# A change to a kernel

A Trainium2 kernel in raw Bass. Each change is traced through the code before it is run; then its result is given, and at the end why.

## The inputs

From the reference program:

~~~python
kernel_name = 'mk_cond_seq_d4_seqx_r4_95fc21'
~~~

The reference program's inputs, by name, type and shape:

~~~text
x: float32 [8, 512, 256]
itok_B_34_63: int32 [8]
fside_Bx16xSxS_0: float32 [8, 16, 512, 512]
itok_B_0_15: int32 [8]
condB_theta: float32 [8]
condB_phi: float32 [8]
mask_Bx1xSxS_bk0: bool [8, 1, 512, 512]
L0_cond_W_ada: float32 [256, 512]
L0_cond_b_ada: float32 [512]
L0_cond_Wq: float32 [256, 256]
L0_cond_bq: float32 [256]
L0_cond_Wk: float32 [256, 256]
L0_cond_bk: float32 [256]
L0_cond_Wv: float32 [256, 256]
L0_cond_bv: float32 [256]
L0_cond_Wo: float32 [256, 256]
L0_cond_bo: float32 [256]
L0_cond_W1: float32 [256, 1024]
L0_cond_b1: float32 [1024]
L0_cond_W2: float32 [1024, 256]
L0_cond_b2: float32 [256]
L0_cond_g2: float32 [256]
L0_cond_beta2: float32 [256]
L1_cond_down_W: float32 [64, 256]
L1_cond_down_b: float32 [64]
L1_cond_up_W: float32 [256, 64]
L1_cond_up_b: float32 [256]
L1_cond_expert_W: float32 [16, 64, 64]
L1_cond_expert_b: float32 [16, 64]
L1_cond_domain_emb: float32 [16, 64]
L1_cond_ln_gamma: float32 [256]
L1_cond_ln_beta: float32 [256]
L3_cond_down_W: float32 [64, 256]
L3_cond_down_b: float32 [64]
L3_cond_up_W: float32 [256, 64]
L3_cond_up_b: float32 [256]
L3_cond_expert_W: float32 [16, 64, 64]
L3_cond_expert_b: float32 [16, 64]
L3_cond_domain_emb: float32 [16, 64]
L3_cond_ln_gamma: float32 [256]
L3_cond_ln_beta: float32 [256]
~~~

## The kernel

This version passes the check below. Parts that the changes do not touch are left out, as marked.

~~~python
from contextlib import ExitStack
import numpy as np
import concourse.bass as bass
from concourse import mybir
F32 = mybir.dt.float32
BF16 = mybir.dt.bfloat16
F32R = mybir.dt.float32r
I32 = mybir.dt.int32
U8 = mybir.dt.uint8
ALU = mybir.AluOpType
ACT = mybir.ActivationFunctionType
P = 128
B, S, D, H, HD, F = 8, 512, 256, 16, 16, 1024
A, E = 64, 16
QT = S // P
DC = D // P
# ... lines 17 to 47 left out
AT_PARTS = TOP - 45056
AT_Q, AT_K = AT_PARTS + 12288, AT_PARTS + 28672
SHARED = [
    ("w_parts", [6, DC, D], F32R, AT_PARTS), ("w1_raw", [DC, F], F32, AT_PARTS),
    ("stack_q", [H, S], BF16, AT_Q), ("w1h", [DC, F], F32R, AT_Q),
# ... lines 53 to 59 stand in the diff
    eng.sem_inc(sem, 1)
class Count:
    def __init__(self, sem, per, ahead):
        self.sem, self.per, self.ahead = sem, per, ahead
# ... lines 64 to 67 left out
def load_layouts(d):
    v = dict(
        x=d["x"].rearrange("b (t p) d -> p b t d", p=P),
        bias=d["fside_Bx16xSxS_0"].rearrange("b h (t p) k -> p (b h) t k", p=P),
# ... lines 72 to 77 left out
def setup_programs(nc, ctx, d, v, k, bank, w_ada):
    def sb(name, shape, dt=F32):
        return ctx.enter_context(nc.sbuf_tensor(name, shape, dt))
    def sem(name):
        return ctx.enter_context(nc.semaphore(name))
# ... lines 83 to 85 left out
    tok, dom = toks[:, 0], toks[:, 1]
# ... lines 87 to 89 left out
    emb = sb("emb", [P, DC, B])
# ... lines 91 to 133 left out
        link(dve.tensor_copy(k["domf"][:, 0], dom))
        link(dve.tensor_scalar(k["domf"][:, 1], k["domf"][:, 0], 0.0, E - 1.0, ALU.max, ALU.min))
        link(dve.tensor_copy(k["domi"][:], k["domf"][:, 1]))
        link(dve.tensor_tensor(k["domf"][:, 2], k["domf"][:, 0], k["domf"][:, 1], ALU.is_equal))
        link(dve.tensor_scalar(k["domf"][:, 3], k["domf"][:, 2], -1.0, 1.0, ALU.mult, ALU.add))
# ... lines 139 to 206 left out
def attention_block(nc, d, v, k, x1_dram, pieces_dram):
    with ExitStack() as ctx:
        def sb(name, shape, dt=F32):
            return ctx.enter_context(nc.sbuf_tensor(name, shape, dt))
        def ps(name):
            return ctx.enter_context(nc.psum_tensor(name, [P, 512], F32))
        def sem(name):
            return ctx.enter_context(nc.semaphore(name))
# ... lines 215 to 224 left out
        proj = sb("proj", [P, 2, S])
# ... lines 226 to 228 left out
        vst = sb("vst", [P, QT, D])
# ... lines 230 to 232 left out
        bias = k["big"]
        prob = sb("prob", [P, NT, S])
        nmax = sb("nmax", [P, NT])
        pt = sb("pt", [P, G + 1, QT, S])
        osb = sb("osb", [P, S])
        rsum = sb("rsum", [P, QT, G, 1])
# ... lines 239 to 246 stand in the diff
        spare = [ps(f"spare{i}") for i in range(2)]
# ... lines 248 to 281 left out
        pool_apart = sem("pool_apart")
# ... lines 283 to 297 left out
        first_loads = [(xin[:], v["x"][:, 0], x_in.sem)] + [(dst, src, early_in) for dst, src in early]
        first_loads += [(mraw[:], v["mask"][:, 0], mask_in.sem)] + [(dst, src, weights_in) for dst, src in later]
# ... lines 300 to 308 left out
        def read_of(use, b):
# ... lines 310 to 312 left out
            count = dict(XT=xt_done, Q=proj_done, K=proj_done, V=vst_done, O=normed, C=cont_done, W=x1_done)[what]
            if what in "QK":
                i = 2 * i + "QK".index(what)
            return count.sem, count.at(b - back, i + 1)
        @block.sync
        def _(sp):
            setup["load"](sp)
            for m, (dst, src, arrived) in enumerate(first_loads):
                sp.dma_start(dst, src).then_inc(arrived, 16)
# ... lines 322 to 358 left out
            def store_first_pieces(qk):
                for i, n in enumerate((3, 3, 2)):
                    sp.wait_ge(piece_made, 3 * qk + i + 1)
                    to = slice(3 * i, 3 * i + n) if qk == 0 else slice(i, NP8, 3)
                    sp.dma_start(pieces_dram[qk, 0, to].rearrange("i p t -> p i t"),
                                 pieces[:, qk, i:i + 1].to_broadcast([P, n, S])).then_inc(pieces_out[0][qk].sem, 16)
# ... lines 365 to 368 left out
            def store_x1(b):
                sp.wait_ge(x1_done.sem, x1_done.at(b, DC))
                apart(sp, sp_apart)
                sp.dma_start(x1_dram[bass.ds(b, 1)].rearrange("o p c t -> (o p) c t"), x1[:]
                             ).then_inc(x1_out.sem, 16)
# ... lines 374 to 381 stand in the diff
                for h in range(H):
# ... lines 383 to 390 left out
                    if last and h == HEADS_OF_LOADS["first"]:
                        sp.wait_ge(cut_done.sem, cut_done.at(B - 2, 4))
                        sp.wait_ge(x1_out.sem, x1_out.at(0, 16))
                        sp.dma_start(proj[:], x1_dram[0]).then_inc(k["first_in"], 16)
# ... lines 395 to 411 left out
            for heads, arrived in ((slice(0, FIRST_HEADS), first_heads_in), (slice(FIRST_HEADS, HC), stack_in[0].sem)):
# ... lines 413 to 429 left out
        def _(pe):
            ident = k["ident"]
# ... lines 432 to 644 left out
            def normalise(b, banks=None):
                dve.wait_ge(std_done.sem, std_done.at(b, 1))
                link(dve.reciprocal(rstd[:], std[:]))
                for t in range(QT):
                    last = dve.tensor_scalar(xin[:, t], xin[:, t] if banks is None else first_tile(banks, t), mv[:, t, 0:1], rstd[:, t:t + 1],
                                             ALU.subtract, ALU.mult)
                last.then_inc(xhat_done.sem, 1)
# ... lines 652 to 750 left out
            dve.tensor_copy(ident_bf[:], k["ident"][:]).then_inc(ident_bf_made, 1)
# ... lines 752 to 860 left out
        def _(pool):
# ... lines 862 to 867 left out
            def cut(b, u):
# ... lines 869 to 872 left out
                high, mid, low = (pieces[:, qk, i, :] for i in range(3))
# ... lines 874 to 878 left out
                pool.tensor_tensor(low, rest[:], mid, ALU.subtract).then_inc(cut_done.sem, 1)
# ... lines 880 to 891 left out
            def early_mask_term(b, t, first=False):
                if t == 0:
                    pool.wait_ge(mask_in.sem, mask_in.at(b, 16))
                if not first:
                    pool.wait_ge(scored.sem, scored.at(b, QT * (EARLY_HEADS - 1) + t + 1))
                    if t == 0:
                        pool.wait_ge(masked.sem, masked.at(b, sum(h < EARLY_HEADS for h in POOL_HEADS)))
# ... lines 899 to 921 left out
            def split_first_layer(step):
# ... lines 923 to 926 left out
                else:
                    pool.wait_ge(k["w1_made"], 1)
                    pool.tensor_tensor(w1l, w1_raw, w1h, ALU.subtract).then_inc(k["w1_made"], 1)
            def split_second_layer():
                w2_raw, _ = raw_views(k["big"])
                w2h, w2l, made = k["w2h"], k["w2l"], k["w2_made"]
                pool.wait_ge(k["w1_made"], 2)
                pool.wait_ge(k["w2_in"], 16)
                pool.tensor_copy(w2h[:], w2_raw).then_inc(made, 1)
                pool.wait_ge(scored.sem, scored.at(B - 1, STEPS))
# ... lines 937 to 976 stand in the diff
                if not first:
                    pool.wait_ge(x1_done.sem, x1_done.at(b, DC))
                apart(pool, pool_apart)
                pool.tensor_scalar(xres[:], xt[:], 1.0, 0.0, ALU.mult, ALU.add).then_inc(res_done.sem, 1)
# ... lines 981 to 1028 left out
def network_block(nc, d, v, k, x1_dram):
    with ExitStack() as ctx:
        def sb(name, shape, dt=F32):
            return ctx.enter_context(nc.sbuf_tensor(name, shape, dt))
# ... lines 1033 to 1041 stand in the diff
        x1r = sb("x1r", [P, DC, S])
        x2 = sb("x2", [P, DC, S])
        x4 = sb("x4", [P, DC, S])
        xh = sb("xh", [P, 3, QT, D])
        feat, hh, hl = k["xt"], k["xth"], k["xtl"]
        NGT = 4
        g = k["big"][:, 0]
# ... lines 1049 to 1055 stand in the diff
        mv = sb("mv3", [P, 3, QT, 2])
        std = sb("std3", [P, 3, QT])
        rstd = sb("rstd3", [P, 3, QT])
        eps = sb("eps3", [P, 1])
        bank = [ctx.enter_context(nc.psum_tensor(f"bank{i}", [P, 512], F32)) for i in range(8)]
        def count(name, per, made=0):
            return Count(sem(name), per, -made)
        def wait(eng, signal, j, n):
            value = signal.at(j, n)
            if value > 0:
                eng.wait_ge(signal.sem, value)
# ... lines 1067 to 1072 left out
        shifted = [None] + [count(f"shifted{i}", 1) for i in (1, 2)]
        rstd_done = [count(f"rstd_done{i}", 1, made=int(i == 0)) for i in range(3)]
        norm_done = [count(f"norm_done{i}", 1, made=int(i == 0)) for i in range(3)]
# ... lines 1076 to 1083 left out
        x4_done = count("x4_done", DC)
        high_done = [count(f"high_done{i}", DC) for i in range(2)]
        low_done = [count(f"low_done{i}", DC) for i in range(2)]
# ... lines 1087 to 1096 stand in the diff
        eps_set, half_set = sem("eps_set"), sem("half_set")
        minus_half = sb("minus_half3", [P, QT])
# ... lines 1099 to 1114 stand in the diff
        END_A, END_B = (6, 7), (0, 1)
        def cols(h):
            return slice(h * EH, (h + 1) * EH)
        def nth(l, h):
            return 2 * l + h + 1
        dve_apart = sem("dve_apart3")
        pool_apart = sem("pool_apart3")
        sp_apart = sem("sp_apart3")
# ... lines 1123 to 1129 stand in the diff
        def on(j, lag):
            return not isinstance(j, int) or 0 <= j - lag < B
# ... lines 1132 to 1172 left out
        def _(pe):
            ident = k["ident"]
            T_BANK = (6, 2, 4)
            def to_tokens(j, i, src, ready):
                wait(pe, ready, j, ready.per)
                if i == 0:
# ... lines 1179 to 1184 stand in the diff
                    wait(pe, x3_done[0], j + 1, DC)
# ... lines 1186 to 1191 left out
            def to_features(j, i):
                wait(pe, norm_done[i], j, 1)
# ... lines 1194 to 1200 left out
            def first_layer(j, f):
# ... lines 1202 to 1208 left out
                col = slice(f * P, (f + 1) * P)
# ... lines 1210 to 1214 left out
            def second_layer(j, n):
# ... lines 1216 to 1222 stand in the diff
                for m in range(q * size, (q + 1) * size):
                    w, f, gx = parts[m]
                    if c == 0 and w is not w2l:
# ... lines 1226 to 1231 left out
            def down(j, l, at=None):
                wait(pe, low_done[l], j, DC)
                wait(pe, high_done[l], j, DC)
                wait(pe, norm_done[0], j + (l + 2), 1)
                parts = [(w, c, x) for c in range(DC) for w, x in ((dwh, x24h), (dwh, x24l), (dwl, x24h))]
                for n, (w, c, x) in enumerate(parts):
                    last = pe.matmul(bank[6 + l if at is None else at][:, :], w[:, l, c].rearrange("p r a -> p (r a)"),
# ... lines 1239 to 1262 stand in the diff
                if on(j, 2):
                    to_tokens(j - 2, 1, x3[:, 0], x3_done[0])
                for n in range(2 * FC):
                    if on(j, 0) and n >= FC:
                        second_layer(j, n - FC)
                    elif j > 0 and on(j, 0) or j == 0 and n >= FIRST_F:
                        first_layer(j, n)
                    if n == 0 and on(j, 3):
                        to_tokens(j - 3, 2, x3[:, 1], x3_done[1])
                    if n == TOKENS_AT and on(j, -1):
                        to_tokens(j + 1, 0, x1t, x1t_in)
                    if n == TO_ROTATE_AT and on(j, 2):
# ... lines 1275 to 1286 stand in the diff
            for j in range(0, 3):
# ... lines 1288 to 1293 left out
            def last_down(l, h):
                pe.wait_ge(end_high, DC * nth(l, h))
                pe.wait_ge(end_low, DC * nth(l, h))
                high, low = (x[:, :, cols(h)] for x in end_x24[l])
                parts = [(w, c, x) for c in range(DC) for w, x in ((dwh, high), (dwh, low), (dwl, high))]
                for n, (w, c, x) in enumerate(parts):
# ... lines 1300 to 1318 stand in the diff
                if l == 0:
                    wait(pe, x2_done, z, DC)
                for t in range(ET):
                    for c in range(DC):
                        tok = h * EH + t * P
                        last = pe.transpose(bank[END_B[h]][:, t * D + c * P:t * D + (c + 1) * P],
                                            end_x3[:, l, c, tok:tok + P], ident[:])
                last.then_inc(end_tok, 1)
            def last_features(h):
                pe.wait_ge(end_norm, nth(0, h))
# ... lines 1329 to 1333 left out
            to_tokens(y - 1, 2, x3[:, 1], x3_done[1])
            to_tokens(y, 1, x3[:, 0], x3_done[0])
# ... lines 1336 to 1343 stand in the diff
            last_tokens(0, 0)
            last_tokens(0, 1)
            last_features(0)
            last_features(1)
# ... lines 1348 to 1357 stand in the diff
            last_tokens(1, 0)
            last_tokens(1, 1)
        @block.vector
        def _(dve):
# ... lines 1362 to 1392 left out
            def turned_low(j):
                for c in range(DC):
                    wait(dve, high_done[1], j, c + 1)
                    dve.tensor_tensor(x24l[:, 1, c], x4[:, c], x24h[:, 1, c], ALU.subtract
                                      ).then_inc(low_done[1].sem, 1)
            def hidden_low(j, l):
# ... lines 1399 to 1408 stand in the diff
                                         ALU.add, ALU.add).then_inc(done.sem, 1)
# ... lines 1410 to 1416 stand in the diff
                    wait(dve, x1r_in, j, 16)
                    wait(dve, x3_done[0], j - 1, DC)
                add(w2_done, j, c + 1, c, c, k["b2"], x1r, x2, x2_done)
            def tile(i, t):
                return bank[(6, 2, 4)[i] + t // 2][:, (t % 2) * D:(t % 2 + 1) * D]
            def statistics(j, i):
# ... lines 1423 to 1431 left out
                if i > 0:
                    wait(dve, stat_done[i], j, 1)
                    apart(dve, dve_apart)
                    dve.tensor_scalar(std[:, i], mv[:, i, :, 1], EPS, None, ALU.add).then_inc(shifted[i].sem, 1)
            def normalise(j, i):
                if i == 0:
                    wait(dve, std_done[i], j, 1)
                    dve.reciprocal(rstd[:, i], std[:, i]).then_inc(rstd_done[i].sem, 1)
                wait(dve, rstd_done[i], j, 1)
                if i == 2:
                    wait(dve, scaled, j - 1, 1)
                for t in range(QT):
                    last = dve.tensor_scalar(features(xh[:, i, t], i), halves(tile(i, t)), mv[:, i, t, 0:1],
                                             rstd[:, i, t:t + 1], ALU.subtract, ALU.mult)
                last.then_inc(norm_done[i].sem, 1)
            def iteration(j):
                if on(j, 2):
                    statistics(j - 2, 1)
                for n in range(2 * FC):
                    if n < FC and on(j, 0):
                        gelu_high(j, n)
                    if n == 0 and on(j, 3):
                        statistics(j - 3, 2)
                    if n == STATISTICS3_AT and on(j, -1):
                        statistics(j + 1, 0)
                    if n == 2 and on(j, 1):
                        low_part(j - 1)
                    if n == ROTATE_AT and j == 1:
                        turn_coefficients()
                    for m, i in ((3, 1), (4, 2), (NORMALISE3_AT, 0)):
                        if n == m and on(j, NORM_LAG[i]):
                            normalise(j - NORM_LAG[i], i)
                    if n == TURN_AT and on(j, 2):
# ... lines 1465 to 1476 stand in the diff
                    take_network(j, 0)
                if on(j, 2):
# ... lines 1479 to 1500 left out
            def last_low(l, h):
                src = (x2, end_x4)[l]
                for c in range(DC):
                    dve.wait_ge(end_high, DC * (nth(l, h) - 1) + c + 1)
                    high, low = (x[:, c, cols(h)] for x in end_x24[l])
                    dve.tensor_tensor(low, src[:, c, cols(h)], high, ALU.subtract).then_inc(end_low, 1)
            def last_hidden_low(l, h):
# ... lines 1508 to 1522 stand in the diff
                for t in range(ET):
                    last = dve.bn_stats(end_stats[:, l, ET * h + t], bank[END_B[h]][:, t * D:(t + 1) * D])
# ... lines 1525 to 1530 left out
            def last_normalise(l, h):
                dve.wait_ge(end_root, nth(l, h))
# ... lines 1533 to 1537 left out
            def last_output(h):
                dve.wait_ge(end_norm, nth(1, h))
# ... lines 1540 to 1542 left out
                dve.tensor_tensor(tiles, tiles, beta, ALU.add).then_inc(end_out, 1)
# ... lines 1544 to 1547 left out
            def output_before_last():
                wait(dve, norm_done[2], y, 1)
# ... lines 1550 to 1552 left out
                dve.tensor_tensor(res[:], res[:], beta, ALU.add).then_inc(out_made.sem, 1)
            statistics(y - 1, 2)
            last_low(0, 0)
            last_low(0, 1)
# ... lines 1557 to 1568 stand in the diff
            last_normalise(0, 0)
# ... lines 1570 to 1572 left out
            last_turned(1)
# ... lines 1574 to 1585 stand in the diff
            last_statistics(1, 0)
# ... lines 1587 to 1594 left out
        def _(act):
            def gelu(j, f):
# ... lines 1597 to 1604 left out
            def high_part(j):
                for c in range(DC):
                    wait(act, x2_done, j, c + 1)
                    act.copy(x24h[:, 0, c], x2[:, c]).then_inc(high_done[0].sem, 1)
            def turned_high(j):
                wait(act, down_done[1], j - 1, 1)
                for c in range(DC):
                    wait(act, x4_done, j, c + 1)
                    act.copy(x24h[:, 1, c], x4[:, c]).then_inc(high_done[1].sem, 1)
            def hidden(j, l, at=None):
                wait(act, down_done[l], j, 1)
# ... lines 1616 to 1627 stand in the diff
            def network_input(j):
# ... lines 1629 to 1641 left out
            def iteration(j):
                for n in range(2 * FC):
# ... lines 1644 to 1651 left out
                    if n == ROTATE_AT and on(j, 2):
# ... lines 1653 to 1664 stand in the diff
                iteration(j)
# ... lines 1666 to 1669 left out
            def last_high(h):
                for c in range(DC):
                    wait(act, x2_done, z, c + 1)
                    act.copy(end_x24[0][0][:, c, cols(h)], x2[:, c, cols(h)]).then_inc(end_high, 1)
            def last_rotated(h):
                for c in range(DC):
                    act.wait_ge(end_x4_done, DC * h + c + 1)
                    act.copy(end_x24[1][0][:, c, cols(h)], end_x4[:, c, cols(h)]).then_inc(end_high, 1)
            def last_hidden(l, h):
                act.wait_ge(end_down, nth(l, h))
# ... lines 1680 to 1690 stand in the diff
                    act.activation(end_feat[:, c, cols(h)], bank[END_A[h]][:, c * EH:(c + 1) * EH], ACT.Identity,
                                   bias=turn[:, 2, c, z:z + 1], scale=turn[:, 0, c, z:z + 1]).then_inc(end_feats, 1)
            def normalise_before_last():
                wait(act, stat_done[2], z, 1)
                wait(act, scaled, y - 1, 1)
                for t in range(QT):
                    last = act.activation(features(xh[:, 2, t], 2), halves(bank[4 + t // 2][:, (t % 2) * D:(t % 2 + 1) * D]), ACT.Identity,
                                          bias=std[:, 2, t:t + 1], scale=rstd[:, 2, t:t + 1])
                last.then_inc(norm_done[2].sem, 1)
            last_high(0)
# ... lines 1701 to 1708 stand in the diff
            last_rotation_input(1)
# ... lines 1710 to 1720 stand in the diff
            def gelu_low(j, f):
# ... lines 1722 to 1724 left out
                pool.tensor_tensor(gl[:, f], g[:, f % NGT], gh[:, f], ALU.subtract).then_inc(gl_done.sem, 1)
            def network_low(j):
# ... lines 1727 to 1742 stand in the diff
            def output(j):
                wait(pool, norm_done[2], j, 1)
                wait(pool, stored, j - 1, 16)
                pool.tensor_tensor(res[:], xh[:, 2], k["gamma"][:, None, :].to_broadcast([P, QT, D]), ALU.mult
                                   ).then_inc(scaled.sem, 1)
                wait(pool, scaled, j, 1)
                pool.tensor_tensor(res[:], res[:], k["beta"][:, None, :].to_broadcast([P, QT, D]), ALU.add
# ... lines 1750 to 1761 stand in the diff
                        if n == INVERSE_AT[i] and on(j, NORM_LAG[i]):
# ... lines 1763 to 1774 left out
            def last_root(l, h):
                pool.wait_ge(end_shifted, nth(l, h))
# ... lines 1777 to 1791 stand in the diff
def build(nc, d):
# ... lines 1793 to 1795 left out
    with ExitStack() as ctx:
        def sb(name, shape, dt=F32):
            return ctx.enter_context(nc.sbuf_tensor(name, shape, dt))
        k = dict(
            ident=sb("ident", [P, P]),
# ... lines 1801 to 1813 stand in the diff
            k[n] = sb(n, [P, DC, S], F32R)
        for n, shape, dt, at in SHARED:
# ... lines 1816 to 1818 left out
        at = 0
# ... lines 1820 to 1829 left out
def kernel(**inputs):
# ... lines 1831 to 1833 left out
    arrays = {}
    for name in INPUTS:
        a = np.asarray(inputs[name])
        if name.endswith("down_W") or name.endswith("up_W"):
            a = a.T
# ... lines 1839 to 1852 stand in the diff
    late = [arrays.pop("L0_cond_" + w) for w in BY_FEATURE[len(VECTORS):]]
    late += [arrays.pop("L1_cond_down_W").reshape(DC, P, A).transpose(1, 0, 2).reshape(P, -1)]
# ... lines 1855 to 1866 left out
    arrays["vecs"] = np.concatenate(
        [np.tile(angles, (P, 1)), freq.astype(np.float32).reshape(P, 1), pairs]
        + [arrays.pop("L0_cond_" + w) for w in VECTORS], 1)
    toks = [arrays.pop(n).reshape(1, 1, B) for n in ("itok_B_34_63", "itok_B_0_15")]
    arrays["toks"] = np.ascontiguousarray(np.tile(np.concatenate(toks, 1), (P, 1, 1)).astype(np.int32))
# ... lines 1872 to 1877 left out
~~~

## The check

Each version is built for the chip and then run in the instruction-level simulator with its race detector on. The run must end, and the outputs must be finite and agree with the reference within bounds. A version can fail by a data race, a semaphore race, a deadlock, NaN or inf, wrong values, a read of memory that it has not written, or a refusal by the build. The simulator fills memory that was never written with NaN and refuses most reads of bytes that still belong to an earlier tile.

## Change 1, to the kernel above

~~~diff
--- before.py
+++ after.py
@@ -53,7 +53,6 @@
     ("stack_k", [H, S], BF16, AT_K), ("w1l", [DC, F], F32R, AT_K),
     ("w2h", [FC, D], F32R, AT_PARTS), ("w2l", [FC, D], F32R, AT_K + 8192),
     ("dwh", [2, DC, 2, A], F32R, AT_PARTS + 8192), ("dwl", [2, DC, 2, A], F32R, AT_PARTS + 10240),
-    ("uwh", [2, D], F32R, AT_Q + 12288), ("uwl", [2, D], F32R, AT_Q + 14336),
 ]
 HALVES = (slice(0, A), slice(A, P))
 def apart(eng, sem):
@@ -239,8 +238,8 @@
         con = sb("con", [P, QT, D])
         cont = sb("cont", [P, DC, S])
         x1 = sb("x1", [P, DC, S])
-        wid, wsel = (t[:].rearrange("p i n -> p (i n)").rearrange("p (i b a) -> p i b a", i=2, a=A) for t in (proj, vst))
-        bsel = sb("bsel", [P, 2, B])
+        wid, wsel = (t[:].rearrange("p i n -> p (i n)").rearrange("p (b r a) -> p b r a", r=2, a=A) for t in (proj, vst))
+        bsel = sb("bsel", [P, B])
         s_bank = [ps(f"s_bank{i}") for i in range(3)]
         t_bank = [ps(f"t_bank{i}") for i in range(2)]
         o_bank = ps("o_bank")
@@ -374,8 +373,8 @@
             def load_expert(b):
                 apart(sp, sp_apart)
                 e = sp.value_load(k["domi"][0:1, bass.ds(b, 1)], min_val=0, max_val=E - 1)
-                sp.dma_start(k["expert"][:, bass.ds(b, 1)].rearrange("p o l a -> p (o l a)"),
-                             d["experts"][bass.ds(e, 1)].rearrange("e p l a -> (e p) (l a)")).then_inc(k["chosen"], 16)
+                sp.dma_start(k["expert"][:, bass.ds(b, 1)].rearrange("p o a -> p (o a)"),
+                             d["experts"][bass.ds(e, 1)].rearrange("e p a -> (e p) a")).then_inc(k["chosen"], 16)
             def iteration(b, first=False, last=False):
                 if not last and not first:
                     load_x(b)
@@ -937,40 +936,38 @@
                 pool.wait_ge(made, 1)
                 pool.tensor_tensor(w2l[:], w2_raw, w2h[:], ALU.subtract).then_inc(made, 1)
             def split_conditions():
-                dwh, dwl, uwh, uwl, made = (k[n] for n in ("dwh", "dwl", "uwh", "uwl", "w2_made"))
+                dwh, dwl, made = (k[n] for n in ("dwh", "dwl", "w2_made"))
                 pool.wait_ge(k["late_in"], 16)
                 for l in range(2):
                     for r in range(2):
                         last = pool.tensor_copy(dwh[:, l, :, r], k["down_w"][:, l])
                 last.then_inc(made, 1)
-                pool.tensor_copy(uwh[:], k["up_w"]).then_inc(made, 1)
-                pool.wait_ge(made, 4)
+                pool.wait_ge(made, 3)
                 for l in range(2):
                     for r in range(2):
                         last = pool.tensor_tensor(dwl[:, l, :, r], k["down_w"][:, l], dwh[:, l, :, r], ALU.subtract)
                 last.then_inc(made, 1)
-                pool.tensor_tensor(uwl[:], k["up_w"], uwh[:], ALU.subtract).then_inc(made, 1)
             def mix_link(n, ins):
                 ins.then_inc(k["mix_step"], 1)
                 pool.wait_ge(k["mix_step"], n)
             def mix_experts(step):
                 domf = k["domf"]
-                expert_w = k["expert_w"].rearrange("p b l a -> p l b a")
-                expert_b, domain_emb = (k["expert"][:, :, :, A + i].rearrange("p b l -> p l b") for i in range(2))
+                expert_w = k["expert_w"].rearrange("p b (r a) -> p b r a", r=2)
+                expert_b, domain_emb = (k["expert"][:, :, 2 * A + i] for i in range(2))
                 if step < 2:
                     if step == 0:
                         pool.wait_ge(spare_full[FIRST_T % 2], SpareBanks("last").full(FIRST_T, B - 1))
                     rows = HALVES[step]
-                    unit = k["ident"][rows, None, None, rows].to_broadcast([A, 2, B, A])
+                    unit = k["ident"][rows, None, None, rows].to_broadcast([A, B, 2, A])
                     mix_link(step + 1, pool.tensor_tensor(
-                        wid[rows], unit, domf[rows, None, 3, :, None].to_broadcast([A, 2, B, A]), ALU.mult))
+                        wid[rows], unit, domf[rows, 3, :, None, None].to_broadcast([A, B, 2, A]), ALU.mult))
                 elif step == 2:
                     pool.wait_ge(k["chosen"], 16 * B)
-                    mix_link(3, pool.tensor_tensor(wsel, expert_w, domf[:, None, 2, :, None].to_broadcast([P, 2, B, A]),
+                    mix_link(3, pool.tensor_tensor(wsel, expert_w, domf[:, 2, :, None, None].to_broadcast([P, B, 2, A]),
                                                    ALU.mult))
                 else:
                     mix_link(4, pool.tensor_tensor(expert_w, wsel, wid, ALU.add))
-                    mix_link(5, pool.tensor_tensor(bsel[:], expert_b, domf[:, None, 2].to_broadcast([P, 2, B]), ALU.mult))
+                    mix_link(5, pool.tensor_tensor(bsel[:], expert_b, domf[:, 2], ALU.mult))
                     pool.tensor_tensor(k["expert_b"][:], bsel[:], domain_emb, ALU.add).then_inc(k["mix_step"], 1)
             def keep_residual(b, first=False):
                 pool.wait_ge(xt_done.sem, xt_done.at(b, DC))
@@ -1033,9 +1030,9 @@
         def sem(name):
             return ctx.enter_context(nc.semaphore(name))
         w1h, w1l = k["w1h"], k["w1l"]
-        w2h, w2l, dwh, dwl, uwh, uwl = (k[n] for n in ("w2h", "w2l", "dwh", "dwl", "uwh", "uwl"))
-        ew = sb("ew", [P, 2, 2, A])
-        ewh, ewl = (sb(n, [P, 2, 2, A], F32R) for n in ("ewh", "ewl"))
+        w2h, w2l, dwh, dwl = (k[n] for n in ("w2h", "w2l", "dwh", "dwl"))
+        uwh, uwl = (sb(n, [P, 5, D], F32R) for n in ("uwh", "uwl"))
+        up_b = sb("up_b", [P, 2, DC, B])
         turn = sb("turn", [P, 3, DC, B])
         turn_part = sb("turn_part", [P, DC, B])
         _, x1t = raw_views(k["big"])
@@ -1049,7 +1046,7 @@
         gh, gl = (sb(n, [P, FC, S], F32R) for n in ("gh", "gl"))
         x24h, x24l = (sb(n, [P, 2, DC, S], F32R) for n in ("x24h", "x24l"))
         wide = sb("wide", [P, 2, S])
-        hid, exo = (sb(n, [P, 2, S], F32R) for n in ("hid", "exo"))
+        hid = sb("hid", [P, 2, S], F32R)
         x3 = k["big"][:, 1].rearrange("p (l c) s -> p l c s", l=2)
         res = nc.alloc_sbuf_tensor_at("res", [P, QT, D], F32, offset=AT_Q + 8192)
         stats = sb("stats3", [P, 3, QT, 6])
@@ -1087,10 +1084,8 @@
         down_done = [count(f"down_done{i}", 1) for i in range(2)]
         gelu_done = [count(f"gelu_done{i}", 2) for i in range(2)]
         hid_done = [count(f"hid_done{i}", 1) for i in range(2)]
-        ew_done = [count(f"ew_done{i}", 3) for i in range(2)]
-        expert_done = [count(f"expert_done{i}", 1) for i in range(2)]
-        exw_done = [count(f"exw_done{i}", 2) for i in range(2)]
-        exo_done = [count(f"exo_done{i}", 1) for i in range(2)]
+        composed, uwh_done, uwl_done = ([sem(f"{n}{i}") for i in range(2)] for n in ("composed", "uwh_done", "uwl_done"))
+        bias_composed, bias_made = sem("bias_composed"), sem("bias_made")
         up_done = [count(f"up_done{i}", 1) for i in range(2)]
         x3_done = [count(f"x3_done{i}", DC) for i in range(2)]
         scaled, out_made = count("scaled", 1), count("out_made", 1)
@@ -1099,16 +1094,16 @@
         w2_in = k["w2_in"]
         EH, ET = S // 2, QT // 2
         end_x24 = [(x24h[:, 0], x24l[:, 0]), (gh[:, 0:DC], gh[:, DC:2 * DC])]
-        end_hid, end_exo, end_wide = (hid[:, 0], gl[:, 0]), (exo[:, 0], gl[:, 1]), (wide[:, 0], g[:, 2])
+        end_hid, end_wide = (hid[:, 0], gl[:, 0]), (wide[:, 0], g[:, 2])
         end_feat, end_x4 = g[:, 0:DC], k["big"][:, 2, 0:DC]
         end_x3 = k["big"][:, 3].rearrange("p (l c) s -> p l c s", l=2)
         end_xh = (xh[:, 0], k["big"][:, 2, DC:2 * DC].rearrange("p i (u d) -> p (i u) d", d=D))
         end_res = x3[:, 0].rearrange("p c (u d) -> p (c u) d", d=D)
         end_stats, end_mv = sb("end_stats", [P, 2, QT, 6]), sb("end_mv", [P, 2, QT, 2])
         end_std, end_rstd = sb("end_std", [P, 2, QT]), sb("end_rstd", [P, 2, QT])
-        end_high, end_low, end_down, end_gelu, end_hidden, end_expert, end_wided, end_exod, end_up, end_sum, end_tok, \
+        end_high, end_low, end_down, end_gelu, end_hidden, end_up, end_sum, end_tok, \
             end_shifted, end_root, end_norm = (sem("end_" + n) for n in (
-                "high", "low", "down", "gelu", "hidden", "expert", "wided", "exod", "up", "sum", "tok", "shifted", "root",
+                "high", "low", "down", "gelu", "hidden", "up", "sum", "tok", "shifted", "root",
                 "norm"))
         end_back, end_feats, end_x4_done, end_out, end_stored, end_step = (
             sem("end_" + n) for n in ("back", "feats", "x4", "out", "stored", "step"))
@@ -1123,7 +1118,8 @@
         assert nc.sbuf_bytes_remaining >= TOP - AT_PARTS
         block = ctx.enter_context(nc.Block())
         TOKENS_AT, STATISTICS3_AT, NORMALISE3_AT, DEVIATION3_AT, INPUT_AT = 3, 5, 7, 8, 10
-        TO_ROTATE_AT, ROTATE_AT, DOWN_AT, EXPERT_AT, UP_AT = 7, 9, 11, 13, 14
+        TO_ROTATE_AT, ROTATE_AT, COMPOSE_AT, DOWN_AT, UP_AT = 7, 9, 10, 11, 13
+        LAST_COMPOSE_AT = 12
         TURN_AT = 8
         NORM_LAG = (-1, 2, 3)
         INVERSE_AT = (None, 1, 2)
@@ -1179,6 +1175,9 @@
                     wait(pe, x3_done[1], j - 4, DC)
                 elif i == 1:
                     wait(pe, feat_done[0], j + 2, DC)
+                    if j == B - 2:
+                        for l in range(2):
+                            pe.wait_ge(uwl_done[l], B - l)
                 elif j == B - 2:
                     wait(pe, norm_done[2], j - 1, 1)
                 else:
@@ -1216,7 +1215,7 @@
                 c, q = n // 4, n % 4
                 parts = [(w, f, gh) for f in range(FC) for w in (w2h, w2l)] + [(w2h, f, gl) for f in range(FC)]
                 if c == q == 0 and isinstance(j, int) and j == 0:
-                    pe.wait_ge(k["w2_made"], 6)
+                    pe.wait_ge(k["w2_made"], 4)
                 if q == 0:
                     wait(pe, g_done, j, FC - 1 + c)
                 size = len(parts) // 4
@@ -1239,24 +1238,27 @@
                                      x[:, l, c, :],
                                      start=(n == 0), stop=(n == len(parts) - 1))
                 last.then_inc(down_done[l].sem, 1)
-            def expert(j, l, at=None):
+            def compose_biases():
+                pe.wait_ge(k["mix_step"], 6)
+                for l in range(2):
+                    for c in range(DC):
+                        last = pe.matmul(bank[4 + l][:, D + c * B:D + (c + 1) * B],
+                                         k["up_w"][HALVES[l], l, c * P:(c + 1) * P], k["expert_b"][HALVES[l]],
+                                         start=True, stop=True)
+                    last.then_inc(bias_composed, 1)
+            def compose(places):
+                for at, col, j, l in places:
+                    pe.matmul(bank[at][:, col * D:(col + 1) * D], k["expert_w"][HALVES[l], j], k["up_w"][HALVES[l], l],
+                              start=True, stop=True).then_inc(composed[l], 1)
+            def up(j, l, at=None):
+                at, u = ((4, 6)[l], l) if at is None else (at, 3)
                 wait(pe, hid_done[l], j, 1)
-                wait(pe, ew_done[l], j, 3)
-                for n, w in enumerate((ewh, ewl)):
-                    last = pe.matmul(bank[6 + l if at is None else at][:, :], w[:, l].rearrange("p r a -> p (r a)"),
-                                     hid[:, l, :],
-                                     start=(n == 0), stop=(n == 1))
-                last.then_inc(expert_done[l].sem, 1)
-            def up(j, l, at=None):
-                at = (4, 6)[l] if at is None else at
-                wait(pe, exo_done[l], j, 1)
+                pe.wait_ge(uwl_done[l], j + 1)
                 if l == 0:
                     wait(pe, norm_done[2], j - 2, 1)
-                elif at is None:
-                    wait(pe, exo_done[0], j + 1, 1)
                 for c in range(DC):
                     for n, w in enumerate((uwh, uwl)):
-                        last = pe.matmul(bank[at + c][:, :], w[:, l, c * P:(c + 1) * P], exo[:, l, :],
+                        last = pe.matmul(bank[at + c][:, :], w[:, u, c * P:(c + 1) * P], hid[:, l, :],
                                          start=(n == 0), stop=(n == 1))
                 last.then_inc(up_done[l].sem, 1)
             def iteration(j):
@@ -1275,12 +1277,17 @@
                         to_features(j - 2, 1)
                     if n == INPUT_AT and on(j, -1):
                         to_features(j + 1, 0)
+                    if n == COMPOSE_AT and on(j, 1):
+                        if j == 1:
+                            compose_biases()
+                        wait(pe, norm_done[2], j - 3, 1)
+                        compose([(4 + l, 0, j - (1 + l), l) for l in range(2) if on(j, 1 + l)])
+                    if n == LAST_COMPOSE_AT and j == B - 1:
+                        compose([(2, 0, j, 0), (3, 0, j - 1, 1), (3, 1, j, 1)])
                     for l in range(2):
                         if on(j, 1 + l):
                             if n == DOWN_AT:
                                 down(j - (1 + l), l)
-                            if n == EXPERT_AT:
-                                expert(j - (1 + l), l)
                             if n == UP_AT + l:
                                 up(j - (1 + l), l)
             pe.wait_ge(k["w1_made"], 2)
@@ -1300,19 +1307,13 @@
                     last = pe.matmul(bank[END_A[h]][:, 0:EH], w[:, l, c].rearrange("p r a -> p (r a)"), x[:, c],
                                      start=(n == 0), stop=(n == len(parts) - 1))
                 last.then_inc(end_down, 1)
-            def last_expert(l, h):
+            def last_up(l, h):
                 pe.wait_ge(end_hidden, nth(l, h))
-                wait(pe, ew_done[l], z, 3)
-                for n, w in enumerate((ewh, ewl)):
-                    last = pe.matmul(bank[END_A[h]][:, 0:EH], w[:, l].rearrange("p r a -> p (r a)"), end_hid[l][:, cols(h)],
-                                     start=(n == 0), stop=(n == 1))
-                last.then_inc(end_expert, 1)
-            def last_up(l, h):
-                pe.wait_ge(end_exod, nth(l, h))
+                pe.wait_ge(uwl_done[l], z + 1 - l)
                 for c in range(DC):
                     for n, w in enumerate((uwh, uwl)):
-                        last = pe.matmul(bank[END_A[h]][:, c * EH:(c + 1) * EH], w[:, l, c * P:(c + 1) * P],
-                                         end_exo[l][:, cols(h)], start=(n == 0), stop=(n == 1))
+                        last = pe.matmul(bank[END_A[h]][:, c * EH:(c + 1) * EH], w[:, (2, 4)[l], c * P:(c + 1) * P],
+                                         end_hid[l][:, cols(h)], start=(n == 0), stop=(n == 1))
                 last.then_inc(end_up, 1)
             def last_tokens(l, h):
                 pe.wait_ge(end_sum, DC * nth(l, h))
@@ -1336,8 +1337,6 @@
             keep_busy(pe, bank[6], busy, 14)
             last_down(0, 0)
             last_down(0, 1)
-            last_expert(0, 0)
-            last_expert(0, 1)
             last_up(0, 0)
             last_up(0, 1)
             to_features(y, 1)
@@ -1348,10 +1347,7 @@
             down(y, 1, at=2)
             last_down(1, 0)
             last_down(1, 1)
-            expert(y, 1, at=2)
             up(y, 1, at=2)
-            last_expert(1, 0)
-            last_expert(1, 1)
             to_tokens(y, 2, x3[:, 1], x3_done[1])
             last_up(1, 0)
             last_up(1, 1)
@@ -1399,10 +1395,19 @@
                 wait(dve, gelu_done[l], j, 2)
                 dve.tensor_tensor(hid[A:P, l], wide[A:P, l], hid[A:P, l], ALU.subtract
                                   ).then_inc(hid_done[l].sem, 1)
-            def expert_low(j, l):
-                wait(dve, exw_done[l], j, 2)
-                dve.tensor_tensor(exo[A:P, l], wide[A:P, l], exo[A:P, l], ALU.subtract
-                                  ).then_inc(exo_done[l].sem, 1)
+            def up_biases():
+                dve.wait_ge(bias_composed, 2)
+                for l in range(2):
+                    for c in range(DC):
+                        last = dve.tensor_scalar(up_b[:, l, c], bank[4 + l][:, D + c * B:D + (c + 1) * B],
+                                                 k["up_b"][:, l, c:c + 1], None, ALU.add)
+                last.then_inc(bias_made, 1)
+                dve.wait_ge(bias_made, 1)
+            def up_low(j, l, at, first, number=1):
+                dve.wait_ge(uwh_done[l], j + 1)
+                made = slice(first, first + number)
+                dve.tensor_tensor(uwl[:, made], bank[at][:, 0:number * D].rearrange("p (l d) -> p l d", d=D), uwh[:, made],
+                                  ALU.subtract).then_inc(uwl_done[l], 1)
             def add(ready, j, n, pbank, c, bias, resid, dst, done):
                 wait(dve, ready, j, n)
                 dve.scalar_tensor_tensor(dst[:, c], bank[pbank][:, :], bias[:, c:c + 1], resid[:, c],
@@ -1410,7 +1415,7 @@
             def take_up(j, l, at=None):
                 at = (4, 6)[l] if at is None else at
                 for c in range(DC):
-                    add(up_done[l], j, 1, at + c, c, k["up_b"][:, l], (x2, x4)[l], x3[:, l],
+                    add(up_done[l], j, 1, at + c, c, up_b[:, l, :, j], (x2, x4)[l], x3[:, l],
                         x3_done[l])
             def take_network(j, c):
                 if c == 0:
@@ -1465,12 +1470,19 @@
                         take_turned(j - 2)
                     if n == ROTATE_AT and on(j, 2):
                         turned_low(j - 2)
+                    if n == COMPOSE_AT and on(j, 1):
+                        if j == 1:
+                            up_biases()
+                        for l in range(2):
+                            if on(j, 1 + l):
+                                up_low(j - (1 + l), l, 4 + l, l)
+                    if n == LAST_COMPOSE_AT and j == B - 1:
+                        up_low(j, 0, 2, 2)
+                        up_low(j - 1, 1, 3, 3, number=2)
                     for l in range(2):
                         if on(j, 1 + l):
                             if n == DOWN_AT:
                                 hidden_low(j - (1 + l), l)
-                            if n == EXPERT_AT:
-                                expert_low(j - (1 + l), l)
                 if on(j, 1):
                     take_up(j - 1, 0)
                 if on(j, 0):
@@ -1508,15 +1520,11 @@
                 dve.wait_ge(end_gelu, 2 * nth(l, h))
                 dst = end_hid[l][A:P, cols(h)]
                 dve.tensor_tensor(dst, end_wide[l][A:P, cols(h)], dst, ALU.subtract).then_inc(end_hidden, 1)
-            def last_expert_low(l, h):
-                dve.wait_ge(end_wided, 2 * nth(l, h))
-                dst = end_exo[l][A:P, cols(h)]
-                dve.tensor_tensor(dst, end_wide[l][A:P, cols(h)], dst, ALU.subtract).then_inc(end_exod, 1)
             def last_take(l, h):
                 dve.wait_ge(end_up, nth(l, h))
                 for c in range(DC):
                     dve.scalar_tensor_tensor(end_x3[:, l, c, cols(h)], bank[END_A[h]][:, c * EH:(c + 1) * EH],
-                                             k["up_b"][:, l, c:c + 1], (x2, end_x4)[l][:, c, cols(h)], ALU.add, ALU.add
+                                             up_b[:, l, c, z:z + 1], (x2, end_x4)[l][:, c, cols(h)], ALU.add, ALU.add
                                              ).then_inc(end_sum, 1)
             def last_statistics(l, h):
                 dve.wait_ge(end_tok, nth(l, h))
@@ -1557,12 +1565,10 @@
             statistics(y, 1)
             last_hidden_low(0, 0)
             last_hidden_low(0, 1)
-            normalise(y - 1, 2)
-            last_expert_low(0, 0)
-            last_expert_low(0, 1)
             normalise(y, 1)
             last_take(0, 0)
             last_take(0, 1)
+            normalise(y - 1, 2)
             last_statistics(0, 0)
             last_statistics(0, 1)
             take_turned(y)
@@ -1574,12 +1580,9 @@
             last_low(1, 0)
             last_low(1, 1)
             hidden_low(y, 1)
-            expert_low(y, 1)
             last_hidden_low(1, 0)
             last_hidden_low(1, 1)
             take_up(y, 1, at=2)
-            last_expert_low(1, 0)
-            last_expert_low(1, 1)
             statistics(y, 2)
             last_take(1, 0)
             last_take(1, 1)
@@ -1616,12 +1619,12 @@
                 for dst in (hid, wide):
                     act.activation(dst[:, l], bank[6 + l if at is None else at][:, :], ACT.Gelu, bias=k["down_b"][:, l:l + 1]
                                    ).then_inc(gelu_done[l].sem, 1)
-            def expert_high(j, l, at=None):
-                wait(act, expert_done[l], j, 1)
-                wait(act, exo_done[l], j - 1, 1)
-                for dst in (exo, wide):
-                    act.activation(dst[:, l], bank[6 + l if at is None else at][:, :], ACT.Identity,
-                                   bias=k["expert_b"][:, l, bass.ds(j, 1)]).then_inc(exw_done[l].sem, 1)
+            def up_high(j, l, at, first, number=1):
+                act.wait_ge(composed[l], j + number)
+                if first < 2:
+                    wait(act, up_done[l], j - 1, 1)
+                made = slice(first, first + number)
+                act.copy(uwh[:, made], bank[at][:, 0:number * D].rearrange("p (l d) -> p l d", d=D)).then_inc(uwh_done[l], 1)
             def deviation(j, i):
                 wait(act, stat_done[i], j, 1)
                 act.activation(std[:, i], mv[:, i, :, 1], ACT.Sqrt, bias=eps[:, 0:1]).then_inc(std_done[i].sem, 1)
@@ -1653,12 +1656,17 @@
                         turned_high(j - 2)
                     if n == INPUT_AT and on(j, -1):
                         network_input(j + 1)
+                    if n == COMPOSE_AT and on(j, 1):
+                        for l in range(2):
+                            if on(j, 1 + l):
+                                up_high(j - (1 + l), l, 4 + l, l)
+                    if n == LAST_COMPOSE_AT and j == B - 1:
+                        up_high(j, 0, 2, 2)
+                        up_high(j - 1, 1, 3, 3, number=2)
                     for l in range(2):
                         if on(j, 1 + l):
                             if n == DOWN_AT:
                                 hidden(j - (1 + l), l)
-                            if n == EXPERT_AT:
-                                expert_high(j - (1 + l), l)
             act.wait_ge(eps_set, 1)
             act.wait_ge(k["late_in"], 16)
             for j in range(0, 3):
@@ -1680,11 +1688,6 @@
                 for dst in (end_hid[l], end_wide[l]):
                     act.activation(dst[:, cols(h)], bank[END_A[h]][:, 0:EH], ACT.Gelu, bias=k["down_b"][:, l:l + 1]
                                    ).then_inc(end_gelu, 1)
-            def last_expert_high(l, h):
-                act.wait_ge(end_expert, nth(l, h))
-                for dst in (end_exo[l], end_wide[l]):
-                    act.activation(dst[:, cols(h)], bank[END_A[h]][:, 0:EH], ACT.Identity,
-                                   bias=k["expert_b"][:, l, z:z + 1]).then_inc(end_wided, 1)
             def last_rotation_input(h):
                 act.wait_ge(end_back, h + 1)
                 for c in range(DC):
@@ -1701,8 +1704,6 @@
             last_high(1)
             last_hidden(0, 0)
             last_hidden(0, 1)
-            last_expert_high(0, 0)
-            last_expert_high(0, 1)
             rotation_input(y)
             turned_high(y)
             last_rotation_input(0)
@@ -1710,11 +1711,8 @@
             last_rotated(0)
             last_rotated(1)
             hidden(y, 1, at=2)
-            expert_high(y, 1, at=2)
             last_hidden(1, 0)
             last_hidden(1, 1)
-            last_expert_high(1, 0)
-            last_expert_high(1, 1)
             normalise_before_last()
         @block.gpsimd
         def _(pool):
@@ -1727,16 +1725,6 @@
                 for c in range(DC):
                     wait(pool, feat_done[0], j, c + 1)
                     pool.tensor_tensor(hl[:, c], feat[:, c], hh[:, c], ALU.subtract).then_inc(hl_done.sem, 1)
-            def expert_parts(j, l):
-                wait(pool, expert_done[l], j - 1, 1)
-                apart(pool, pool_apart)
-                pool.tensor_copy(ew[:, l], k["expert_w"][:, bass.ds(j, 1), l].to_broadcast([P, 2, A])
-                                 ).then_inc(ew_done[l].sem, 1)
-                wait(pool, ew_done[l], j, 1)
-                apart(pool, pool_apart)
-                pool.tensor_copy(ewh[:, l], ew[:, l]).then_inc(ew_done[l].sem, 1)
-                wait(pool, ew_done[l], j, 2)
-                pool.tensor_tensor(ewl[:, l], ew[:, l], ewh[:, l], ALU.subtract).then_inc(ew_done[l].sem, 1)
             def inverse_root(j, i):
                 wait(pool, shifted[i], j, 1)
                 pool.tensor_tensor(rstd[:, i], std[:, i], minus_half[:], ALU.pow).then_inc(rstd_done[i].sem, 1)
@@ -1750,12 +1738,6 @@
                                    ).then_inc(out_made.sem, 1)
             def iteration(j):
                 for n in range(2 * FC):
-                    if n == 0:
-                        if j == 1:
-                            pool.wait_ge(k["mix_step"], 6)
-                        for l in range(2):
-                            if on(j, 1 + l):
-                                expert_parts(j - (1 + l), l)
                     if n < FC and on(j, 0):
                         gelu_low(j, n)
                     for i in (1, 2):
@@ -1777,15 +1759,11 @@
                 tiles = slice(ET * h, ET * (h + 1))
                 pool.tensor_tensor(end_rstd[:, l, tiles], end_std[:, l, tiles], minus_half[:, 0:ET], ALU.pow
                                    ).then_inc(end_root, 1)
-            expert_parts(z, 0)
             inverse_root(y - 1, 2)
-            expert_parts(y, 1)
             inverse_root(y, 1)
-            pool.wait_ge(end_exod, 2)
-            output(y - 1)
             last_root(0, 0)
             last_root(0, 1)
-            expert_parts(z, 1)
+            output(y - 1)
             inverse_root(y, 2)
             last_root(1, 0)
             last_root(1, 1)
@@ -1801,13 +1779,13 @@
             vecs=sb("vecs", [P, 61]), toks=sb("toks", [P, 2, B], I32),
             big=sb("big", [P, NB, QT, S]),
             late=sb("late", [P, LATE_WIDTH]),
-            expert=sb("expert", [P, B, 2, A + 2]), expert_b=sb("expert_b", [P, 2, B]), domf=sb("domf", [P, 4, B]), domi=sb("domi", [P, B], I32),
+            expert=sb("expert", [P, B, 2 * A + 2]), expert_b=sb("expert_b", [P, B]), domf=sb("domf", [P, 4, B]), domi=sb("domi", [P, B], I32),
             late_in=ctx.enter_context(nc.semaphore("late_in")), w1_in=ctx.enter_context(nc.semaphore("w1_in")),
             w2_in=ctx.enter_context(nc.semaphore("w2_in")), x1t_in=ctx.enter_context(nc.semaphore("x1t_in")),
             chosen=ctx.enter_context(nc.semaphore("chosen")),
             ada=sb("ada", [P, 4, B]), trig=sb("trig", [P, 6, B]), rot=sb("rot", [P, 2, B]),
         )
-        k["expert_w"] = k["expert"][:, :, :, 0:A]
+        k["expert_w"] = k["expert"][:, :, 0:2 * A]
         for n in ("xin", "xt"):
             k[n] = sb(n, [P, QT, D] if n == "xin" else [P, DC, S])
         for n in ("xth", "xtl"):
@@ -1839,14 +1817,12 @@
         elif name in ("L0_cond_Wq", "L0_cond_Wk", "L0_cond_bq", "L0_cond_bk"):
             a = a.reshape(-1, DC, HC, HD).swapaxes(2, 3).reshape(a.shape)
             a = a.reshape(-1, P).T if a.ndim == 1 else a
-        elif name.endswith("expert_W"):
-            a = a.transpose(0, 2, 1)
         elif name == "L1_cond_up_b" or name in ["L0_cond_" + w for w in BY_FEATURE]:
             a = a.reshape(-1, P).T
         arrays[name] = np.ascontiguousarray(a)
     experts = [[arrays.pop(f"L{n}_cond_{w}") for w in ("expert_W", "expert_b", "domain_emb")] for n in (1, 3)]
-    experts = [np.concatenate([w, bias[:, :, None], emb[:, :, None]], 2) for w, bias, emb in experts]
-    arrays["experts"] = np.ascontiguousarray(np.tile(np.stack(experts, 2), (1, 2, 1, 1)))
+    experts = [np.concatenate([w, w, bias[:, :, None], emb[:, :, None]], 2) for w, bias, emb in experts]
+    arrays["experts"] = np.ascontiguousarray(np.concatenate(experts, 1))
     arrays["ident"] = np.eye(P, dtype=np.float32)
     place = np.arange(P) % 2
     pairs = np.stack([place == 0, place == 1], 1).astype(np.float32)
~~~

### Trace

1. The diff in order.
 - `SHARED` loses `uwh` and `uwl`.
 - `wid`/`wsel` become `(b r a)` views of `proj`/`vst`, and `bsel` is `[P, B]`.
 - `load_expert` copies `[P, 130]` rows.
 - `split_conditions` drops the up-weight split, so `w2_made` ends at 4 instead of 6.
 - `mix_experts` is reindexed.
 - `uwh`/`uwl` become `[P, 5, D]`, and `up_b` is new. `ew*` and `exo` go.
 - New semaphores are `composed`, `uwh_done`, `uwl_done`, `bias_composed` and `bias_made`.
 - PE gains `compose_biases` and `compose` on banks 4, 5, 2 and 3. `up` reads `hid`.
 - DVE gains `up_biases` and `up_low`; ACT gains `up_high`.
 - The expert stages, their tail calls and the pool `expert_parts` go. `normalise(y - 1, 2)` and `output(y - 1)` move later.
 - On the host, `expert_W` is no longer transposed and the layers are stacked on partitions.

2. Host shapes: does the row length match? `[w, w, bias, emb]` on axis 2 gives 64+64+1+1 = 130, and two layers on axis 1 give 128 partitions. The tile is `[P, B, 2 * A + 2]`, so each load is 128 x 130. `wid` needs 8*2*64 = 1024 elements; `proj` has 2*512 and `vst` 4*256. These agree.

3. Algebra. `compose` has lhsT `expert_w[HALVES[l], j]`, which is [64, 128] and untransposed (out, in twice), with rhs `up_w[HALVES[l], l]` as [64, 256]. The result is [128, 256], indexed by the expert's input with both halves equal. `hid` holds the high part in rows 0-63 and the low part in 64-127, so `up` sums both. The bias product `up_w` x `expert_b` gives [128, 8] per `c`, to which `up_b` is added. For l=1 both operands start at partition 64. The values are sound.

4. `mix_step`: two in steps 0 and 1, then 3, 4, 5, 6; `compose_biases` waits 6 before any read of `expert_w` or `expert_b`. `w2_made`: two from the second layer, `dwh` makes 3, `dwl` makes 4; the pool waits 3 and PE waits 4. These counts agree.

5. Composition counts with B=8. For l=0, trips j=1..7 compose items 0..6, so `composed[0]` reaches 7, and the last composition makes 8. For l=1, j=2..7 give 6, then items 6 and 7 make 8. `up_high(j - 1, 1, 3, 3, number=2)` waits 6+2 = 8. `uwh_done[1]` and `uwl_done[1]` end at 7. `up(y, 1)` waits 7; `last_up(1)` waits z+1-1 = 7; `last_up(0)` waits 8; `to_tokens(y, 1)` waits 8 and 7. No wait asks for too much. Slots: 2 is z for l=0, 3 is y for l=1, 4 is z for l=1, matching `u = 3` and `(2, 4)[l]`.

6. Reuse of `uwh`/`uwl`: `up_high` waits `up_done[l]` of item j-1 before overwriting slots 0 and 1, and DVE follows through `uwh_done`. Reuse of `hid`: `hidden` waits `down_done`, and the new down is issued behind the old `up`; the Trainium skill's TensorE page says MATMULs complete in program order. Both are covered.

7. Are banks 2 and 3 free at n=12 of j=7? `to_tokens(5, 1)` filled them, and `to_features(5, 1)` at n=7 waits `norm_done[1]`. The banks of `to_features` are in left-out lines. If it uses 2 and 3, `down(5, 1)` at n=11 waits `low_done[1]` and `high_done[1]`, which follow the `x4` made from those features. `to_features(j + 1, 0)` does not run at j=7. The later `to_tokens(6, 1)` has the explicit `uwl_done` waits. Closed.

8. Are banks 4 and 5 free at n=10 of j=3? `wait(pe, norm_done[2], j - 3, 1)` covers the token tiles of item 0, and the `to_tokens(1, 1)` at the top of the trip waited `x3_done[0]`, so `take_up` has read the earlier `up`. Closed against older contents.

9. What about two users of bank 4 at j=1? `compose_biases` writes `bank[4 + l][:, D + c * B:...]`, columns 256..271 of banks 4 and 5, and raises `bias_composed` to 2. Next on PE comes `wait(pe, norm_done[2], j - 3, 1)`, whose item is -2; the count is not positive, so `if value > 0` skips it. Then `compose([(4, 0, 0, 0)])` writes columns 0..255 of bank 4. Between them PE has no wait on DVE.

10. DVE at the same point runs `up_biases`: `dve.wait_ge(bias_composed, 2)`, then `tensor_scalar` reads `bank[4][:, D + c * B:...]`. Its end is marked by `bias_made`, and the only printed wait on that is DVE's own. So the DVE read of bank 4 is released by the finish of `compose_biases`, while the PE write of bank 4 simply comes next in PE's queue, and nothing orders one behind the other. The columns are disjoint, so no value is overwritten.

11. Does disjointness rescue it? The Trainium skill's PSUM page says two different engines on one bank x quadrant at one time collide whether or not the columns overlap, and that guarding must go by bank and quadrant. The output spans all 128 partitions, so all four quadrants are shared.

12. A second pair is there too. ACT's `up_high(0, 0, 4, 0)` waits only `composed[0]` >= 1 and reads columns 0..255 of bank 4, with no wait on `bias_made`. DVE may still read columns 256..271. The same page counts read against read. Bank 5 is spared at j=1, because l=1 is not composed until j=2.

13. By contrast, in later trips `up_low` waits `uwh_done` before reading the bank that ACT read, and the pair in bank 3 is taken only after both matmuls (`j + number`). The hole is confined to the first composition.

14. Tail order: `normalise(y - 1, 2)` now follows `last_take(0, 1)`, and its inputs come from earlier PE, DVE and pool steps. The pool runs `last_root(0, *)` before `output(y - 1)`; those need `end_shifted`, which DVE makes after that normalise. No cycle shows. Removing the `end_exod` wait leaves `output` its own `norm_done` and `stored` waits.

15. Space: the network block grows by 10240+128 bytes and loses 3072+4096, a net 3200; `expert` and `expert_b` return 96. The total cannot be formed from the printed lines.

16. Weighing: algebra, counts and slots hold. The one unguarded spot is bank 4 at j=1, with PE writing beside a DVE read and ACT reading beside DVE. It depends on the check treating a bank as the unit, which the hardware rule supports. The forecast is a PSUM bank conflict, ahead of a possible space refusal.

Verdict before the run: it fails with a data race (chance of passing: 32 in 100).

### Result

The version failed with a data race.

~~~text
PsumBankConflict: PSUM bank conflict (core 0): DVE READ(bank4) and the earlier PE WRITE(bank4) both use PSUM bank 4, partitions 0-31, and nothing orders them: the earlier instruction is PE instruction #4201 and engine DVE is only synchronized with PE instructions through #4200.
Prior Instruction I-8082 :  PE Matmult out=[dt.float32@bank4_set:[[512, 128], [1, 256]]] in=[dt.float32@late_set+272:[[1304, 64], [1, 256]], dt.float32@expert_set:[[1040, 64], [1, 128]]] start_tensor_calc=True stop_tensor_calc=True tile_size=(64, 128) tile_position=(0, 0)  update:S[composed0]++1
Current Instruction I-9606 : DVE TensorScalarPtr wait:S[bias_composed]>=2 out=[dt.float32@up_b_set:[[32, 128], [1, 8]]] in=[dt.float32@bank4_set+256:[[512, 128], [1, 8]], dt.float32@late_set+784:[[1304, 128], [1, 1]]] op0=AluOpType.add reverse0=False op1=AluOpType.bypass reverse1=False apply_transpose=False is_tensor_scalar_addr=False is_scalar_tensor_tensor=False is_tensor_tensor_scan=False negate_second_output=False 
Prior Instruction Traceback:
  File 
~~~

## Trying a fix

Steps 9 to 12 found this fault. I-8082 is `compose` writing `bank4`, columns 0..255, which raises `composed0`; I-9606 is `up_biases` reading `bank4_set+256` after `bias_composed` >= 2. DVE knows PE only through #4200, while the write is #4201. PE must wait for `bias_made`.

~~~diff
--- before.py
+++ after.py
@@ -1247,4 +1247,5 @@
                                          start=True, stop=True)
                     last.then_inc(bias_composed, 1)
+                pe.wait_ge(bias_made, 1)
             def compose(places):
                 for at, col, j, l in places:
~~~

`compose` now starts after the DVE reads of banks 4 and 5, and ACT's `up_high` follows through `composed`, so both pairs of step 12 are ordered. DVE's printed work before `up_biases` needs nothing that PE issues after the new wait, so no cycle shows, and no count or space changes. The remaining risk is a second fault in the left-out lines or the reordered tail, hidden so far by this early stop. Chance of passing: 76 in 100.

The patched version passed the check.

The pass confirms that `compose` behind `bias_made` clears the conflict; the patched version was not run on a chip. The patch cures the fault and keeps the whole change. It gives up the overlap of the first `compose` with the bias reads. That includes the bank 5 reads, for which `compose` needs no wait at j=1 because l=1 is first composed at j=2. No other printed place needs mending.

## Why change 1 failed

The rule that decides the case is that of the Trainium skill's PSUM page: two engines are kept apart by bank and quadrant, not by address. Before the change the up biases came ready in `k["up_b"]`, so PE put no bias product into banks 4 and 5. `up` wrote those banks only behind `exo_done` and `norm_done`.

A chip would be exposed too: the page says that overlapping accesses by two engines in one bank and quadrant raise an error and that colliding reads mostly return wrong data. Whether the two overlap in time on a chip was not tried.

The trace in hindsight. The forecast was right. Steps 9 to 11 decided it, and they hold: two engines in bank 4 with only `bias_composed` between them, and disjoint columns dismissed as protection. The message speaks of one bank and its partitions for operands in separate columns, which settles step 16's doubt whether the checker takes the bank as the unit.

Recounted: 7+1 = 8 for `composed[0]`, 6+2 = 8 for `composed[1]`, 3200 bytes net.

Step 12's second pair, ACT reading bank 4 beside DVE, is not named by the message. The patched version orders it, since `composed[0]` now rises only after `bias_made`. Steps 7, 9 and 14 leaned partly on left-out lines: the banks of `to_features`, the body of `Count.at`, and where `end_shifted` is raised. The patched version's pass found no fault there, nor in the space that step 15 left open.

To carry over. When a change puts two results into different columns of one PSUM bank and quadrant, check that the write of the second is ordered against another engine's read of the first, and that two engines' reads there are ordered as well; a semaphore that the reader raises and only the reader waits on orders, by itself, nothing for the writer.
